# A change to a kernel

A Trainium2 kernel in raw Bass. Each change is traced through the code before it is run; then its result is given, and at the end why.

## The inputs

From the reference program:

~~~python
kernel_name = 'mk_seq_postln_d2_jaxref_r8_4a166e'
~~~

The reference program's inputs, by name, type and shape:

~~~text
L0_attn_hidden: float32 [4, 1024, 128]
L0_attn_norm1_w: float32 [128]
L0_attn_norm2_w: float32 [128]
L0_attn_g_wq: float32 [128, 128]
L0_attn_g_kv_down: float32 [128, 32]
L0_attn_g_k_up: float32 [32, 32]
L0_attn_g_v_up: float32 [32, 32]
L0_attn_g_wo: float32 [128, 128]
L0_attn_l_wq: float32 [128, 128]
L0_attn_l_wk: float32 [128, 32]
L0_attn_l_wv: float32 [128, 32]
L0_attn_l_wo: float32 [128, 128]
L0_ffn_Wg: float32 [128, 8]
L0_ffn_bg: float32 [8]
L0_ffn_W1: float32 [8, 128, 512]
L0_ffn_b1: float32 [8, 512]
L0_ffn_W2: float32 [8, 512, 128]
L0_ffn_b2: float32 [8, 128]
L1_attn_W_q: float32 [128, 64]
L1_attn_W_k: float32 [128, 64]
L1_attn_W_v: float32 [128, 64]
L1_attn_W_o: float32 [64, 128]
L1_ffn_wqkv: float32 [2, 128, 1536]
L1_ffn_q_scale: float32 [2, 64]
L1_ffn_k_scale: float32 [2, 64]
L1_ffn_wo: float32 [2, 512, 128]
L1_ffn_ln_g: float32 [2, 128]
L1_ffn_ln_b: float32 [2, 128]
L1_ffn_w1: float32 [2, 128, 682]
L1_ffn_b1: float32 [2, 682]
L1_ffn_w2: float32 [2, 341, 128]
L1_ffn_b2: float32 [2, 128]
~~~

## The kernel

This version passes the check below. Parts that the changes do not touch are left out, as marked.

~~~python
import numpy as np
import concourse.bass as bass
from concourse import mybir
from concourse.alu_op_type import AluOpType as ALU
from contextlib import ExitStack
ACT = mybir.ActivationFunctionType
AX = mybir.AxisListType.X
F32, F16, BF16, I32 = mybir.dt.float32, mybir.dt.float16, mybir.dt.bfloat16, mybir.dt.int32
B, S, D = 4, 1024, 128
NT = S // 128
H, KV, HD = 16, 4, 8
GQ = H // KV
LAT = 32
WIN = 32
PAD = WIN
E, HF = 8, 512
HC = HF // 128
HL = 64
NH, DH, W2 = 8, 64, 64
INNER = NH * DH
DEPTH = 2
HID = int(D * 4 * 2 / 3)
# ... lines 23 to 29 stand in the diff
    t = {}
    t["c_ident"] = np.eye(128, dtype=f)
    loc = np.zeros((128, 128), np.float16)
    kk = np.arange(64)[None, :]
    qq = np.arange(WIN)[:, None]
# ... lines 35 to 40 stand in the diff
    ok = (il <= jl) & (jl <= il + W2)
    later = np.where(ok, 0.0, -1e30).astype(f)
    early = np.concatenate([later[64:], later[:64]])
    first = np.concatenate([later[64:], np.full((64, 64), -1e30, f)])
    t["c_win"] = np.stack([np.concatenate([first, later], 1), np.concatenate([early, later], 1)], 1)
    for name, base in (("g", 1000000.0), ("l", 10000.0)):
# ... lines 47 to 55 left out
    base = ((half + f(0.4 * DH)) / f(1.4 * DH)).astype(f)
    power = ((pos - f(S // 2)) / f(W2 // 2)).astype(f)
    sc = (base[None, :] ** power[:, None]).astype(f)
    c, s = np.cos(fr), np.sin(fr)
    cc, ss, scc = (np.concatenate([a, a], 1) for a in (c, s, sc))
    sg = np.concatenate([-ss[:, :DH // 2], ss[:, DH // 2:]], 1)
# ... lines 62 to 68 left out
    def add(self, kind, *key):
        k = self.next[kind] % self.size[kind]
        self.next[kind] += 1
        n = self.used.get((kind, k), 0)
        self.used[(kind, k)] = n + 1
        assert key not in self.at, key
        self.at[key] = (kind, k, n)
def attention_units(half):
    return [(g, kc, jp) for g in range(KV) for kc in range(4 * half + 4) for jp in range(2)]
def front_labels():
    out = []
    def add(label, pe=0.0, alone=0.0, act=0.0, dve=0.0):
        out.append((label, (pe, max(pe, alone), act, dve)))
    for a in range(2):
# ... lines 83 to 110 left out
        else:
# ... lines 112 to 120 left out
            add(("At", 1, 1), 0.7, 1.5, 0.6)
            add(("wo", 1, 1), 1.5, 2.5, 0, 0.7)
# ... lines 123 to 140 stand in the diff
    for n, p, d, a, v in (("lq", 2, 3, 1, 1.3), ("lk", 2, 3, 1, 2.5), ("lkv", 3.4, 4.5, 0.7, 2.5), ("lv", 2.9, 3, 1, 3),
                          ("lM", 1.7, 1.8, 0, 3), ("ls", 2, 3.5, 0, 1.3), ("lo", 13, 14, 0, 1.2), ("loT", 1.9, 3.3, 1, 0), ("lwo", 2, 4, 0, 1.3)):
# ... lines 143 to 148 left out
    def add(label, pe=0.0, alone=0.0, act=0.0, dve=0.0):
        out.append((label, (pe, max(pe, alone), act, dve)))
# ... lines 151 to 218 left out
def order():
# ... lines 220 to 224 left out
    while at["F"] < B * len(FRONT) or at["B"] < B * len(BACK):
# ... lines 226 to 244 left out
        start, _, who = min((o for o in options if o[0] <= soonest + 0.05), key=lambda o: o[1])
# ... lines 246 to 259 left out
def plan():
# ... lines 261 to 264 left out
    for b in range(B):
        for label, _ in FRONT:
            key = (b, *label)
            n, rest = label[0], label[1:]
            if n == "S":
                half, g, kc, jp = rest
                t.add("D", *key)
# ... lines 272 to 285 stand in the diff
                t.add("B", b, "f" + n, *rest)
            elif n in ("s", "p"):
# ... lines 288 to 290 left out
            elif n == "o":
                t.add("B", b, "fo", rest[0], rest[1] - 3)
            elif n == "t":
# ... lines 294 to 300 stand in the diff
    with ctx:
        def sb(name, shape, dt=F32):
            return ctx.enter_context(nc.sbuf_tensor(name, shape, dt))
        ident = sb("ident", [128, 128])
# ... lines 305 to 308 left out
        tri = sb("tri", [128, 128])
# ... lines 310 to 312 left out
        w_ao = [sb("wo_global", [128, 128]), sb("wo_local", [128, 128])]
# ... lines 314 to 320 stand in the diff
        wqkv = sb("wqkv", [128, DEPTH, 3 * INNER])
        wo = sb("wo", [128, DEPTH, 4, 128])
        w1 = sb("w1", [128, DEPTH, 2 * HID])
# ... lines 324 to 330 stand in the diff
        xT = sb("xT", [128, PAD + S])
        st_a = sb("st_a", [128, 160])
        st_m = sb("st_m", [128, 160])
        st_i = sb("st_i", [128, 160], I32)
        st_y = sb("st_y", [128, 160])
# ... lines 336 to 342 stand in the diff
        Nb = sb("Nb", [128, NT, 128])
# ... lines 344 to 358 left out
        def carve(ar, shape, dt=F32):
            n = int(np.prod(shape[1:]))
            size = {F32: 4, F16: 2}[dt]
            words = (n * size + 31) // 32 * 8
            v = ar[0][0:shape[0], ar[1]:ar[1] + words]
            if dt is F16:
                v = v.bitcast(F16)
            v = v[:, 0:n]
            ar[1] += words
            assert ar[1] * 4 <= ar[2], ar[1] * 4
            names = "abcde"[:len(shape) - 1]
            if len(shape) > 2:
                v = v.rearrange(f"p ({' '.join(names)}) -> p {' '.join(names)}", **{c: s for c, s in zip(names[1:], shape[2:])})
            return v
        fa = arena("front_arena", 46 * 1024 + 128)
# ... lines 374 to 378 left out
        fa[1] = 0
        P = [carve(fa, [128, 1024]) for _ in range(PRING)]
        OT = carve(fa, [128, KV, 512])
        At = carve(fa, [128, NT // 2, 128])
# ... lines 383 to 385 left out
        values_at = fa[1]
        Vaug = carve(fa, [128, NT, KV, 32])
# ... lines 388 to 395 stand in the diff
        lone = carve(fa, [HL, S])
        lkt = carve(fa, [128, NT, HL])
        lvt = carve(fa, [128, NT, HL])
        lM = carve(fa, [HL, NT, HL])
# ... lines 400 to 407 left out
        V = [carve(ba, [128, INNER]) for _ in range(VRING)]
# ... lines 409 to 415 left out
        GL = [carve(ba, [128, 512]) for i in range(2)]
        PD = [ctx.enter_context(nc.psum_tensor(f"PD{i}", [128, 1024], F32)) for i in range(2)]
# ... lines 418 to 423 stand in the diff
                sems[name] = ctx.enter_context(nc.semaphore("s_" + name))
            return sems[name]
        def slot(*key):
            kind, k, n = tk.at[key]
            return banks[kind][k][:, :]
        def fill(pe, *key):
            kind, k, n = tk.at[key]
            if n:
                pe.wait_ge(sg(f"free_{kind}{k}"), n)
            return banks[kind][k][:, :]
        def is_free(eng, *key):
            kind, k, n = tk.at[key]
            eng.wait_ge(sg(f"free_{kind}{k}"), n + 1)
        def filled(*key):
            kind, k, n = tk.at[key]
            return sg(f"full_{kind}{k}")
        def read(eng, *key):
            kind, k, n = tk.at[key]
            eng.wait_ge(sg(f"full_{kind}{k}"), n + 1)
            return banks[kind][k][:, :]
        def freed(*key):
            kind, k, n = tk.at[key]
            return sg(f"free_{kind}{k}")
        def of_tile(name, k, *rest):
            return (k // (DEPTH * NT), name, k // NT % DEPTH, k % NT, *rest)
        def front_at(b, *label):
            return b * len(FRONT) + F_AT[label]
# ... lines 451 to 470 left out
        first, second = [], []
        def ld(dst, src, into=first):
            into.append((dst, src))
# ... lines 474 to 487 left out
        ld(w_ao[0][:, :], A["L0_attn_g_wo"])
        ld(w_ao[1][:, :], A["L0_attn_l_wo"])
# ... lines 490 to 496 stand in the diff
        ld(lwo[:, :], A["L1_attn_W_o"], second)
        ld(raw["win"], A["c_win"], second)
# ... lines 499 to 526 left out
        with nc.Block() as block:
            @block.sync
            def _(sp):
                def load_x(b):
                    src = batch(x_in, b)
# ... lines 532 to 563 stand in the diff
                            for t in range(NT):
# ... lines 565 to 569 left out
                                before = V[(k - 1) % VRING][64:128, :] if t > 0 else V[k % VRING][0:64, :]
                                sp.dma_start(Vsh[k % VRING][64:128, :], before).then_inc(sg(f"v_shift{k % VRING}"), 16)
                                sp.dma_start(Vsh[k % VRING][0:64, :], V[k % VRING][0:64, :]).then_inc(sg(f"v_shift{k % VRING}"), 16)
                        dst = batch(x_out, b)
                        for h in range(2):
                            yield back_at(b, "fin", h)
                            sp.wait_ge(sg("final"), 2 * b + h + 1)
                            for u in range(4):
                                for T in (2 * h, 2 * h + 1):
                                    sp.dma_start(dst[u, :, T], Nv[32 * u:32 * u + 32, T]).then_inc(sg("x_out"), 16)
                interleave(front(), back())
                sp.wait_ge(sg("x_out"), 256 * B)
            @block.tensor
            def _(pe):
# ... lines 584 to 660 left out
                def merged(*parts):
                    todo = [p for p in parts]
                    due = [next(p, None) for p in todo]
                    while any(d is not None for d in due):
                        k = min((d, j) for j, d in enumerate(due) if d is not None)[1]
                        yield due[k]
                        due[k] = next(todo[k], None)
                def local_half(b, half):
                    for g in range(KV):
# ... lines 670 to 675 left out
                        for u8 in range(8):
                            for w in range(2):
                                t0 = 64 * (8 * half + u8) + 32 * w
                                rows = slice(32 * g, 32 * g + 32)
# ... lines 680 to 703 left out
                def front():
# ... lines 705 to 709 left out
                    for b in range(B):
                        for a in range(2):
# ... lines 712 to 733 left out
                            for i in range(2):
# ... lines 735 to 741 left out
                                ins.then_inc(filled(b, "qT", a, i), 1)
# ... lines 743 to 746 left out
                            ins.then_inc(filled(b, "kT", a), 1)
                            if a == 0:
                                for half in range(2):
                                    steps = merged(global_units(b, half), out_heads(b, 0)) if half else global_units(b, half)
# ... lines 751 to 764 left out
                        if b == 0:
# ... lines 766 to 798 stand in the diff
                        for t in range(NT):
                            ins = pe.transpose(p[0:E, 128 * t:128 * t + 128], gates[:, t, :], ident[:, :])
                        ins.then_inc(filled(b, "GT"), 1)
                        yield front_at(b, "b2")
                        is_free(pe, b, "GT")
                        p = fill(pe, b, "b2")
# ... lines 805 to 825 stand in the diff
                    is_free(pe, b, "toT", 3)
                    def project(name, w):
# ... lines 828 to 831 left out
                        ins.then_inc(filled(b, name), 1)
# ... lines 833 to 841 left out
                    ins.then_inc(filled(b, "lkv"), 1)
# ... lines 843 to 849 left out
                    ins.then_inc(filled(b, "lM"), 1)
# ... lines 851 to 1050 left out
            def _(act):
                def out_xT(b, i):
                    yield front_at(b, "toT", i)
                    p = read(act, b, "toT", i)
                    act.activation(xT[:, PAD:PAD + S], p, ACT.Copy).then_inc(freed(b, "toT", i), 1)
# ... lines 1056 to 1077 left out
                def merged(*parts):
                    todo = [p for p in parts]
                    due = [next(p, None) for p in todo]
                    while any(d is not None for d in due):
                        k = min((d, j) for j, d in enumerate(due) if d is not None)[1]
                        yield due[k]
                        due[k] = next(todo[k], None)
                def front():
                    act.wait_ge(sg("zeros"), ZEROS)
                    for b in range(B):
                        for a in range(2):
                            yield from out_xT(b, a)
                            for i in range(2):
# ... lines 1091 to 1096 left out
                                act.activation(QK[:, 4 * i:4 * i + 4, :], p[:, :, 0:160], ACT.Copy).then_inc(freed(b, "qkv", a, i), 1)
                            if a == 1:
# ... lines 1099 to 1104 left out
                                ins.then_inc(freed(b, "vwin"), 1)
                            yield front_at(b, "split", a, 0)
                            act.wait_ge(sg("qn"), 2 * b + a + 1)
                            for s in range(2):
                                act.activation(Qs[:, :, :, :, s, :].rearrange("p t j g d -> p (t j) g d"),
                                               QR[:, :, 0:128].rearrange("p t (j g d) -> p t j g d", j=GQ, g=KV),
                                               ACT.Copy).then_inc(sg("q_hi"), 1)
                            for i in range(2):
                                yield front_at(b, "qT", a, i)
                                p = read(act, b, "qT", a, i).bitcast(F16).rearrange("p (j n) -> p j n", j=2)
                                act.activation(QT[:, 2 * i:2 * i + 2, :], p, ACT.Copy).then_inc(freed(b, "qT", a, i), 1)
                            if a == 0:
                                yield from merged(numerators(b, 0), numerators(b, 1), out_heads(b, 0, 0), out_heads(b, 0, 1))
                            else:
# ... lines 1119 to 1128 stand in the diff
                            act.wait_ge(sg("l_min"), 3 * b + i + 1)
                            act.activation(lm[i], lm[i], ACT.Exp).then_inc(sg("l_exp"), 1)
                        yield front_at(b, "lv")
                        p = read(act, b, "lv")
                        act.activation(lvT, p[0:HL, :], ACT.Copy).then_inc(freed(b, "lv"), 1)
                        yield front_at(b, "loT")
                        p = read(act, b, "loT")
                        act.activation(lOT, p[0:HL, :], ACT.Copy).then_inc(freed(b, "loT"), 1)
# ... lines 1137 to 1156 stand in the diff
                    if name == "xF" and l:
# ... lines 1158 to 1162 left out
                    act.activation(hT[64:128, 512 * h + 1:512 * h + 1 + n], p[64:128, 0:n], ACT.Copy).then_inc(freed(b, "f" + name, l, h), 1)
                def feed_forward(b, l, h):
# ... lines 1165 to 1173 left out
                    act.activation(xTb[:, :], p, ACT.Copy).then_inc(freed(b, "fnF", l, h), 1)
                    for c, (c0, m) in enumerate(CH):
# ... lines 1176 to 1180 left out
                        act.activation(GL[k % 2][0:m, :], p[0:m, :], ACT.Gelu,
                                       bias=fb1[0:m, l, 1, c:c + 1]).then_inc(freed(b, "fw1g", l, h, c), 1)
                def exps(b, l, t, r):
# ... lines 1184 to 1188 left out
                    for h in range(4 * r, 4 * r + 4):
                        c = 128 * (h - 4 * r)
                        ins = act.activation(fP[:, h, :], p[:, c:c + 128], ACT.Exp,
                                             bias=fnm[:, h:h + 1], accum_out=fden[:, h:h + 1])
                    ins.then_inc(freed(b, "fs", l, t, r), 1)
                def square(b, l, t, s):
# ... lines 1195 to 1280 left out
            def _(dve):
                chain = [0]
                def link(ins):
                    chain[0] += 1
                    ins.then_inc(sg("dve_chain"), 1)
                    dve.wait_ge(sg("dve_chain"), chain[0])
                counts = {}
                def signals(ins, name):
                    counts[name] = counts.get(name, 0) + 1
                    ins.then_inc(sg(name), 1)
                    dve.wait_ge(sg(name), counts[name])
# ... lines 1292 to 1294 left out
                def frees(ins, *key):
                    ins.then_inc(freed(*key), 1)
                    is_free(dve, *key)
# ... lines 1298 to 1307 left out
                def layer_norm(b, name):
                    yield front_at(b, name, 0)
                    X = XX[b % 2]
# ... lines 1311 to 1319 left out
                def merged(*parts):
                    todo = [p for p in parts]
                    due = [next(p, None) for p in todo]
                    while any(d is not None for d in due):
                        k = min((d, j) for j, d in enumerate(due) if d is not None)[1]
                        yield due[k]
                        due[k] = next(todo[k], None)
# ... lines 1327 to 1384 left out
                    frees(dve.tensor_tensor(R[:, 4 * half:4 * half + 4, :], base_[:, 4 * half:4 * half + 4, :], p, ALU.add), b, "wo", a, half)
# ... lines 1386 to 1397 left out
                def global_heads(b, half):
                    for i in range(2):
# ... lines 1400 to 1408 left out
                        dve.sem_inc(freed(b, "Ot", half, i), 1)
                    signal("A")
                    yield from project_heads(b, 0, half)
                def local_heads(b, half):
# ... lines 1413 to 1428 left out
                    dve.sem_inc(freed(b, "Ot1", half), 1)
                    signal("A")
# ... lines 1431 to 1440 stand in the diff
                    yield front_at(b, "gate", 1)
                    dve.wait_ge(sg("g_exp"), b + 1)
# ... lines 1443 to 1446 left out
                    rk = rank[:, :].unsqueeze(1).to_broadcast([128, NT, E])
                    for k in range(2):
                        yield front_at(b, "gate", 2 + k)
                        link(dve.tensor_reduce(one, lg, AX, ALU.max))
# ... lines 1451 to 1482 stand in the diff
                    pq = read(dve, b, "lq")[0:HL, :]
# ... lines 1484 to 1507 left out
                    dve.sem_inc(freed(b, "lM"), 1)
                    yield front_at(b, "ls")
                    p = read(dve, b, "ls").rearrange("p (t n) -> p t n", t=NT)
                    frees(dve.tensor_tensor(lA, p, tri[:, :].unsqueeze(1).to_broadcast([128, NT, 128]), ALU.mult), b, "ls")
# ... lines 1512 to 1516 left out
                    frees(dve.tensor_tensor(lO, p[:, :, 0:HL], per_token(HL), ALU.mult), b, "lo")
# ... lines 1518 to 1520 left out
                    frees(dve.tensor_tensor(R[:, :, :], XX[b % 2][:, :, :], p, ALU.add), b, "lwo")
                def front():
                    dve.memset(U[64:96, 2, :], 1.0).then_inc(sg("zeros"), 1)
                    dve.wait_ge(sg("zeros"), ZEROS)
                    dve.wait_ge(sg("weights1"), 16 * len(first))
# ... lines 1526 to 1533 left out
                    dve.sem_inc(freed("w_down"), 1)
# ... lines 1535 to 1538 left out
                    dve.sem_inc(freed("w_kv"), 1)
                    for b in range(B):
# ... lines 1541 to 1546 left out
                        yield from layer_norm(b, "x1")
# ... lines 1548 to 1553 stand in the diff
                        yield from layer_norm(b, "x3")
# ... lines 1555 to 1672 left out
                def back():
# ... lines 1674 to 1696 left out
                    dve.sem_inc(freed("w_b1"), 1)
                    for b in range(B):
                        yield back_at(b, "in")
                        dve.wait_ge(sg("src"), 5 * b + 5)
                        dve.tensor_copy(Xb[:, :, :], XX[b % 2][:, :, :]).then_inc(sg("x_taken"), 1)
# ... lines 1702 to 1706 left out
            def _(pool):
                def front():
                    yield front_at(0, "nrm", 0)
                    pool.memset(xT[:, 0:PAD], 0.0).then_inc(sg("zeros"), 1)
# ... lines 1711 to 1716 stand in the diff
                            yield front_at(b, "nrm", 0)
# ... lines 1718 to 1734 left out
                        pool.wait_ge(sg("set"), 6 * b + 4)
# ... lines 1736 to 1741 stand in the diff
                    while any(d is not None for d in due):
                        k = min((d, j) for j, d in enumerate(due) if d is not None)[1]
                        yield due[k]
                        due[k] = next(todo[k], None)
# ... lines 1746 to 1775 left out
def kernel(**inputs):
# ... lines 1777 to 1779 left out
    arrays, handles = {}, {}
# ... lines 1781 to 1789 stand in the diff
    given["L1_ffn_b1"] = np.ascontiguousarray(b1.reshape(DEPTH, 2, len(CH), 128).transpose(3, 0, 1, 2))
# ... lines 1791 to 1799 left out
~~~

## The check

Each version is built for the chip and then run in the instruction-level simulator with its race detector on. The run must end, and the outputs must be finite and agree with the reference within bounds. A version can fail by a data race, a semaphore race, a deadlock, NaN or inf, wrong values, a read of memory that it has not written, or a refusal by the build. The simulator fills memory that was never written with NaN and refuses most reads of bytes that still belong to an earlier tile.

## Change 1, to the kernel above

~~~diff
--- before.py
+++ after.py
@@ -23,7 +23,10 @@
 CH = [(c * 128, min(128, HID - c * 128)) for c in range((HID + 127) // 128)]
 VRING = 3
 PRING = 4
-WRING = 2
+WRING = 6
+SLOTS = 2 * NT + E - 1
+PAIRS = (SLOTS + 1) // 2
+ROW = HF + HC * 128 + HC
 INV_SQRT_HD = 1.0 / float(np.sqrt(np.float32(HD)))
 def constant_tables():
     f = np.float32
@@ -35,6 +38,8 @@
     ok = (kk <= qq + WIN) & (qq + WIN - kk < WIN)
     loc[:WIN] = np.tile(np.where(ok, 0.0, -30000.0), (1, 2))
     t["c_local"] = loc
+    before = np.where(np.arange(E)[None, :] < np.arange(E)[:, None], 128.0, 0.0)
+    t["c_route"] = np.concatenate([128.0 * np.arange(SLOTS), before.ravel()]).astype(f)
     t["c_tri"] = (np.arange(128)[:, None] <= np.arange(128)[None, :]).astype(f)
     jl = np.arange(128)[:, None]
     il = np.arange(64)[None, :]
@@ -123,18 +128,28 @@
     add(("x1", 0), 0, 6, 0, 6)
     add(("x1", 1), 0, 4.5, 0, 4.5)
     add(("toT", 2), 2, 3, 1.1)
-    for i in range(2 * E + 1):
-        for k in range(2):
-            if i < 2 * E:
-                add(("h", i, k), 1.9, 1.9, 1.4)
-            if i == 0:
-                for s in range(2):
-                    add(("gate", 2 * k + s), 0.5, 0.5, 0, 1.5)
-            if i > 0:
-                add(("eo", i - 1, 2 * k), 1, 1)
-                add(("eo", i - 1, 2 * k + 1), 1, 1, 0, 0.7)
-    add(("GT",), 1, 3, 1)
-    add(("b2",), 2, 4, 0, 1.3)
+    add(("gate", 0), 0.5, 2, 0, 1)
+    add(("gate", 1), 0, 2, 0, 1)
+    add(("gate", 2), 0, 1.5, 0, 1.5)
+    add(("gate", 3), 0, 2, 0, 2)
+    add(("rk",), 0.8, 1.5)
+    add(("GT",), 1, 2.5, 1)
+    add(("b2",), 2, 3, 0, 1.3)
+    add(("slots",), 0, 4, 0, 4)
+    for t in range(NT):
+        add(("sc", t), 0, 3)
+    add(("sT", 0), 1, 2, 1)
+    for i in range(PAIRS):
+        if i in (2, 6):
+            add(("sT", (i + 2) // 4), 1, 1, 1)
+        add(("h", i), 2, 2, 2.9)
+        if i:
+            add(("eo", i - 1), 1, 1, 0, 0.4)
+    add(("eo", PAIRS - 1), 0.5, 4, 0, 0.4)
+    for t in range(NT):
+        add(("ga", t), 0, 3)
+    add(("cmb", 0), 0, 2, 0, 2)
+    add(("cmb", 1), 0, 2, 0, 2)
     add(("x2", 0), 0, 5, 0, 5)
     add(("x2", 1), 0, 4.5, 0, 4.5)
     add(("toT", 3), 2, 3, 1.1)
@@ -272,14 +287,12 @@
                 if kc == 0 and jp == 1:
                     t.add("H", b, "O", half, g)
             elif n in ("toT", "qkv", "vwin", "qT", "kT", "S1", "O1", "Ot", "Ot1", "h", "GT", "b2", "lq", "lk", "lkv", "lv",
-                       "ls", "lo", "loT", "lwo", "At", "wo"):
+                       "ls", "lo", "loT", "lwo", "At", "wo", "sT"):
                 t.add("D", *key)
-            elif n == "lM":
+            elif n in ("lM", "rk", "eo"):
                 t.add("H", *key)
             elif n == "gate" and rest == (0,):
                 t.add("H", b, "gate")
-            elif n == "eo" and rest[1] == 0:
-                t.add("H", b, "eo", rest[0])
         for label, _ in BACK:
             n, rest = label[0], label[1:]
             if n in ("xF", "hF", "hB", "nF", "w1g", "w1a", "w2", "wo"):
@@ -294,7 +307,7 @@
                 t.add("B", b, "ft", rest[0], rest[1] - 1, rest[2])
     return t
 ORDER = order()
-ZEROS = 6
+ZEROS = 7
 def build(nc, A):
     tk = plan()
     ctx = ExitStack()
@@ -314,7 +327,6 @@
         wgate = sb("wgate", [128, E])
         bgate = sb("bgate", [128, E])
         rank = sb("rank", [128, E])
-        b1 = sb("b1", [128, E, HC])
         b2m = sb("b2m", [E, 128])
         lw = sb("lw", [128, 3, HL])
         lwo = sb("lwo", [HL, 128])
@@ -324,7 +336,8 @@
         fb1 = sb("fb1", [128, DEPTH, 2, len(CH)])
         w2 = sb("w2", [128, DEPTH, len(CH), 128])
         xpos = sb("xpos", [128, DEPTH, NT, 2, 2, DH])
-        W12 = [sb(f"W12_{i}", [128, HF + HC * 128]) for i in range(WRING)]
+        route = sb("route", [128, SLOTS + E * E])
+        W12 = [sb(f"W12_{i}", [128, ROW])[:, :] for i in range(2)]
         XX = [sb(f"X{i}", [128, NT, 128]) for i in range(2)]
         R = sb("R", [128, NT, 128])
         N = sb("N", [128, NT, 128])
@@ -336,7 +349,14 @@
         st_t = sb("st_t", [128, 160])
         rden = sb("rden", [128, 64])
         gates = sb("gates", [128, NT, E])
-        gtmp = [sb(f"gtmp{i}", [128, NT, E]) for i in range(4)]
+        tiles, base = (sb(n, [128, E]) for n in ("tiles", "base"))
+        place = sb("place", [128, 2 * NT])
+        place_i = sb("place_i", [128, 2 * NT], I32)
+        place_t = sb("place_t", [128, 2 * NT], I32)
+        rows = sb("rows", [128, 2 * NT], I32)
+        of_slot = sb("of_slot", [1, SLOTS])
+        expert = sb("expert", [1, SLOTS], I32)
+        share = sb("share", [128, 2, NT])
         gone = [sb(f"gone{i}", [128, NT]) for i in range(3)]
         Xb = sb("Xb", [128, NT, 128])
         Rb = sb("Rb", [128, NT, 128])
@@ -388,8 +408,20 @@
         fa[1] = values_at
         Vwin = carve(fa, [128, 16, KV, 2, 16])
         fa[1] = 0
-        hbuf = [carve(fa, [128, HC, 512]) for _ in range(3)]
+        xs = carve(fa, [128, SLOTS, 128])
+        xsT_at = fa[1]
+        Y12 = carve(fa, [128, 2 * NT, 128])
+        fa[1] = xsT_at
+        xsT = [carve(fa, [128, 8 * 128]) for _ in range(2)]
+        hbuf_at = fa[1]
         GT = carve(fa, [E, S])
+        fa[1] = hbuf_at
+        hbuf = [carve(fa, [128, 2, HC, 128]) for _ in range(2)]
+        W12 += [carve(fa, [128, ROW]) for _ in range(WRING - 2)]
+        gtmp = [carve(fa, [128, NT, E]) for _ in range(4)]
+        pick = carve(fa, [128, 2, NT, E])
+        part = carve(fa, [128, 2, NT, E])
+        ones_m = carve(fa, [128, 128])
         fa[1] = 0
         lqT, lvT, lkT = (carve(fa, [HL, S]) for _ in range(3))
         lm = [carve(fa, [HL, S]) for _ in range(2)] + [carve(fa, [128, NT * HL])]
@@ -418,6 +450,8 @@
         PH = [ctx.enter_context(nc.psum_tensor("PH0", [128, 512], F32))]
         PB = [ctx.enter_context(nc.psum_tensor(f"PB{i}", [128, 512], F32)) for i in range(3)]
         banks = {"D": PD, "H": PH, "B": PB}
+        x_rows = nc.dram_tensor("x_rows", (128 * SLOTS, 128), F32).ap()
+        y_rows = nc.dram_tensor("y_rows", (128 * SLOTS, 128), F32).ap()
         sems = {}
         def sg(name):
             if name not in sems:
@@ -490,7 +524,7 @@
         ld(wgate[:, :], A["L0_ffn_Wg"], second)
         ld(bgate[:, :], A["L0_ffn_bg"].partition_broadcast(128), second)
         ld(rank[:, :], A["c_rank"].partition_broadcast(128), second)
-        ld(b1[:, :, :], A["L0_ffn_b1"], second)
+        ld(route[:, :], A["c_route"].partition_broadcast(128), second)
         ld(b2m[:, :], A["L0_ffn_b2"], second)
         for i, n in enumerate(("L1_attn_W_q", "L1_attn_W_k", "L1_attn_W_v")):
             ld(lw[:, i, :], A[n], second)
@@ -532,32 +566,47 @@
                     for u in range(4):
                         for T in range(4):
                             sp.dma_start(Xv[b % 2][32 * u:32 * u + 32, T], src[u, :, T]).then_inc(sg(f"x_in{b % 2}"), 16)
-                def load_expert(e):
-                    sp.dma_start(W12[e % WRING][:, :], A["W12"][e]).then_inc(sg(f"w_in{e % WRING}"), 16)
+                def load_experts(i):
+                    for j in range(2 * i, min(2 * i + 2, SLOTS)):
+                        e = sp.value_load(expert[0:1, j:j + 1], min_val=0, max_val=E - 1)
+                        sp.dma_start(W12[j % WRING], A["W12"][bass.ds(e, 1)].rearrange("o p n -> (o p) n")).then_inc(sg(f"w_in{j % WRING}"), 16)
+                x_slots, y_slots = (r.rearrange("(p t) d -> p t d", t=SLOTS) for r in (x_rows, y_rows))
                 def front():
                     for b in range(B):
                         if b == 0:
                             yield front_at(b, "nrm", 0)
                             load_x(b)
+                            sp.wait_ge(sg("zeros"), ZEROS)
+                            sp.dma_start(x_rows.rearrange("(p t) d -> p t d", t=SLOTS),
+                                         Nb[:, 0:1, :].to_broadcast([128, SLOTS, 128])).then_inc(sg("x_zero"), 16)
                             for dst, s in first:
                                 sp.dma_start(dst, s).then_inc(sg("weights1"), 16)
                             for dst, s in second:
                                 sp.dma_start(dst, s).then_inc(sg("weights2"), 16)
-                        yield front_at(b, "vwin")
-                        for e in range(WRING):
-                            if b:
-                                read(sp, b - 1, "eo", 2 * (E - WRING + e) + 1)
-                            load_expert(e)
                         if b + 1 < B:
                             yield front_at(b, "x1", 0)
                             if b:
                                 sp.wait_ge(sg("x_taken"), 2 * b)
                                 read(sp, b - 1, "fxF", 0, 1)
                             load_x(b + 1)
-                        for e in range(WRING, E):
-                            yield front_at(b, "h", 2 * (e - WRING) + 3, 0)
-                            read(sp, b, "eo", 2 * (e - WRING) + 1)
-                            load_expert(e)
+                        yield front_at(b, "slots")
+                        sp.wait_ge(sg("experts"), b + 1)
+                        for i in range(WRING // 2):
+                            load_experts(i)
+                        yield front_at(b, "sT", 0)
+                        sp.wait_ge(sg("x_rows"), 256 * (b + 1))
+                        for i in range(3):
+                            n = min(8, SLOTS - 8 * i)
+                            sp.dma_start(xs[:, 8 * i:8 * i + n, :], x_slots[:, 8 * i:8 * i + n, :]).then_inc(sg(f"xs_in{i}"), 16)
+                        for i in range(PAIRS):
+                            yield front_at(b, "eo", i)
+                            if i + WRING // 2 < PAIRS:
+                                read(sp, b, "eo", i)
+                                load_experts(i + WRING // 2)
+                            if i % 2:
+                                is_free(sp, b, "eo", i)
+                                n = min(4, SLOTS - 2 * i + 2)
+                                sp.dma_start(y_slots[:, 2 * i - 2:2 * i - 2 + n, :], xs[:, 2 * i - 2:2 * i - 2 + n, :]).then_inc(sg("y_rows"), 16)
                 def back():
                     for b in range(B):
                         for l in range(DEPTH):
@@ -766,33 +815,13 @@
                             pe.wait_ge(sg("weights2"), 16 * len(second))
                         to_t(b, 2, XX[b % 2], as_is)
                         is_free(pe, b, "toT", 2)
-                        for i in range(2 * E + 1):
-                            if i < 2 * E:
-                                e, hb = divmod(i, 2)
-                                for k in range(2):
-                                    yield front_at(b, "h", i, k)
-                                    if hb == 0 and k == 0:
-                                        pe.wait_ge(sg(f"w_in{e % WRING}"), 16 * (E // WRING * b + e // WRING + 1))
-                                    p = fill(pe, b, "h", i, k)
-                                    for c in range(2):
-                                        hc = 2 * k + c
-                                        ins = pe.matmul(p[:, 512 * c:512 * c + 512], W12[e % WRING][:, 128 * hc:128 * hc + 128],
-                                                        xT[:, PAD + 512 * hb:PAD + 512 * hb + 512], start=True, stop=True)
-                                    ins.then_inc(filled(b, "h", i, k), 1)
-                                    if i == 0 and k == 0:
-                                        yield front_at(b, "gate", 0)
-                                        p = fill(pe, b, "gate")
-                                        for t in range(NT):
-                                            ins = pe.matmul(p[:, E * t:E * t + E], xT[:, PAD + 128 * t:PAD + 128 * t + 128], wgate[:, :], start=True, stop=True)
-                                        ins.then_inc(filled(b, "gate"), 1)
-                                    if i:
-                                        for j in range(2):
-                                            yield front_at(b, "eo", i - 1, 2 * k + j)
-                                            second_layer(b, i - 1, 2 * k + j)
-                            else:
-                                for t in range(4):
-                                    yield front_at(b, "eo", i - 1, t)
-                                    second_layer(b, i - 1, t)
+                        yield front_at(b, "gate", 0)
+                        p = fill(pe, b, "gate")
+                        for t in range(NT):
+                            ins = pe.matmul(p[:, E * t:E * t + E], xT[:, PAD + 128 * t:PAD + 128 * t + 128], wgate[:, :], start=True, stop=True)
+                        ins.then_inc(filled(b, "gate"), 1)
+                        yield front_at(b, "rk")
+                        count_ahead(b)
                         yield front_at(b, "GT")
                         pe.wait_ge(sg("gates"), b + 1)
                         p = fill(pe, b, "GT")
@@ -805,21 +834,52 @@
                         for t in range(NT):
                             ins = pe.matmul(p[:, 128 * t:128 * t + 128], GT[:, 128 * t:128 * t + 128], b2m[:, :], start=True, stop=True)
                         ins.then_inc(filled(b, "b2"), 1)
+                        yield from experts(b)
                         yield from linear_attention(b)
-                def second_layer(b, i, t):
-                    e, hb = divmod(i, 2)
-                    if t == 0:
-                        fill(pe, b, "eo", i)
-                        for k in range(2):
-                            is_free(pe, b, "h", i, k)
-                    p = slot(b, "eo", i)
-                    hv = hbuf[i % 3]
-                    for c in range(HC):
-                        ins = pe.matmul(p[:, 128 * t:128 * t + 128], hv[:, c, 128 * t:128 * t + 128],
-                                        W12[e % WRING][:, HF + 128 * c:HF + 128 * c + 128],
-                                        start=(c == 0), stop=(c == HC - 1))
-                    if t == 3:
+                def count_ahead(b):
+                    pe.wait_ge(sg("chosen"), b + 1)
+                    p = fill(pe, b, "rk")
+                    both = gtmp[3].rearrange("p t e -> p (t e)")
+                    pe.matmul(p[:, 0:NT * E], tri[:, :], both, start=True, stop=False, skip_group_check=True)
+                    for t in range(NT):
+                        mine = both[:, E * t:E * t + E]
+                        if t < NT - 1:
+                            later = p[:, E * (t + 1):E * NT].rearrange("p (t e) -> p t e", e=E)
+                            pe.matmul(later, ones_m, mine.unsqueeze(1).to_broadcast([128, NT - 1 - t, E]),
+                                      start=False, stop=(t == NT - 2), skip_group_check=True)
+                        ins = pe.matmul(p[:, E * NT:E * NT + E], ones_m, mine, start=(t == 0), stop=(t == NT - 1), skip_group_check=True)
+                    ins.then_inc(filled(b, "rk"), 1)
+                def rows_turned(b, i):
+                    yield front_at(b, "sT", i)
+                    pe.wait_ge(sg(f"xs_in{i}"), 16 * (b + 1))
+                    p = fill(pe, b, "sT", i)
+                    for t in range(min(8, SLOTS - 8 * i)):
+                        ins = pe.transpose(p[:, 128 * t:128 * t + 128], xs[:, 8 * i + t, :], ident[:, :])
+                    ins.then_inc(filled(b, "sT", i), 1)
+                def first_products(b):
+                    for i in range(PAIRS):
+                        yield front_at(b, "h", i)
+                        p = fill(pe, b, "h", i).rearrange("p (a c n) -> p a c n", a=2, c=HC)
+                        is_free(pe, b, "sT", i // 4)
+                        for j in range(2 * i, min(2 * i + 2, SLOTS)):
+                            loads = (SLOTS - j % WRING + WRING - 1) // WRING
+                            pe.wait_ge(sg(f"w_in{j % WRING}"), 16 * (loads * b + j // WRING + 1))
+                            for c in range(HC):
+                                ins = pe.matmul(p[:, j % 2, c, :], W12[j % WRING][:, 128 * c:128 * c + 128],
+                                                xsT[j // 8 % 2][:, 128 * (j % 8):128 * (j % 8) + 128], start=True, stop=True)
+                        ins.then_inc(filled(b, "h", i), 1)
+                def second_products(b):
+                    for i in range(PAIRS):
+                        yield front_at(b, "eo", i)
+                        p = fill(pe, b, "eo", i)
+                        is_free(pe, b, "h", i)
+                        for j in range(2 * i, min(2 * i + 2, SLOTS)):
+                            for c in range(HC):
+                                ins = pe.matmul(p[:, 128 * (j % 2):128 * (j % 2) + 128], hbuf[i % 2][:, j % 2, c, :],
+                                                W12[j % WRING][:, HF + 128 * c:HF + 128 * c + 128], start=(c == 0), stop=(c == HC - 1))
                         ins.then_inc(filled(b, "eo", i), 1)
+                def experts(b):
+                    yield from merged(rows_turned(b, 0), rows_turned(b, 1), rows_turned(b, 2), first_products(b), second_products(b))
                 def linear_attention(b):
                     yield front_at(b, "toT", 3)
                     to_t(b, 3, XX[b % 2], in_order)
@@ -1119,10 +1179,12 @@
                                 yield from merged(local_numerators(b, 0), local_numerators(b, 1))
                         if b == 0:
                             act.wait_ge(sg("weights2"), 16 * len(second))
-                        yield from merged(out_xT(b, 2), gate_exp(b), gelus(b))
+                        yield from out_xT(b, 2)
+                        yield from gate_exp(b)
                         yield front_at(b, "GT")
                         p = read(act, b, "GT")
                         act.activation(GT, p[0:E, :], ACT.Copy).then_inc(freed(b, "GT"), 1)
+                        yield from merged(rows_turned(b, 0), rows_turned(b, 1), rows_turned(b, 2), gelus(b))
                         yield from out_xT(b, 3)
                         for i, n in enumerate(("lq", "lk", "lkv")):
                             yield front_at(b, n)
@@ -1137,20 +1199,27 @@
                 def gate_exp(b):
                     yield front_at(b, "gate", 1)
                     act.wait_ge(sg("g_lg"), b + 1)
-                    act.activation(gtmp[1][:, :, :], gtmp[0][:, :, :], ACT.Exp).then_inc(sg("g_exp"), 1)
+                    act.activation(gtmp[1], gtmp[0], ACT.Exp).then_inc(sg("g_exp"), 1)
+                def rows_turned(b, i):
+                    yield front_at(b, "sT", i)
+                    n = 128 * min(8, SLOTS - 8 * i)
+                    p = read(act, b, "sT", i)
+                    if i == 2:
+                        read(act, b, "h", 3)
+                    act.activation(xsT[i % 2][:, 0:n], p[:, 0:n], ACT.Copy).then_inc(freed(b, "sT", i), 1)
                 def gelus(b):
-                    for i in range(2 * E):
-                        e, hb = divmod(i, 2)
-                        for k in range(2):
-                            yield front_at(b, "h", i, k)
-                            if i >= 3 and k == 0:
-                                read(act, b, "eo", i - 3)
-                            p = read(act, b, "h", i, k)
-                            for c in range(2):
-                                hc = 2 * k + c
-                                ins = act.activation(hbuf[i % 3][:, hc, :], p[:, 512 * c:512 * c + 512], ACT.Gelu_apprx_tanh,
-                                                     bias=b1[:, e, hc:hc + 1])
-                            ins.then_inc(freed(b, "h", i, k), 1)
+                    for i in range(PAIRS):
+                        yield front_at(b, "h", i)
+                        if i == 0:
+                            read(act, b, "b2")
+                        if i >= 2:
+                            read(act, b, "eo", i - 2)
+                        p = read(act, b, "h", i).rearrange("p (a c n) -> p a c n", a=2, c=HC)
+                        for j in range(2 * i, min(2 * i + 2, SLOTS)):
+                            for c in range(HC):
+                                ins = act.activation(hbuf[i % 2][:, j % 2, c, :], p[:, j % 2, c, :], ACT.Gelu_apprx_tanh,
+                                                     bias=W12[j % WRING][:, HF + HC * 128 + c:HF + HC * 128 + c + 1])
+                        ins.then_inc(freed(b, "h", i), 1)
                 def to_hT(b, name, l, h):
                     yield back_at(b, name, l, h)
                     p = read(act, b, "f" + name, l, h)
@@ -1431,10 +1500,12 @@
                     yield from project_heads(b, 1, half)
                 def gate(b):
                     yield front_at(b, "gate", 0)
+                    ins = dve.memset(ones_m, 1.0)
                     p = read(dve, b, "gate")[:, 0:NT * E].rearrange("p (t e) -> p t e", t=NT)
                     bc = lambda v: v.unsqueeze(2).to_broadcast([128, NT, E])
-                    lg, pr, c0_, c1_ = (g[:, :, :] for g in gtmp)
+                    lg, pr, c0_, both = gtmp
                     one = gone[0][:, :]
+                    link(ins)
                     frees(dve.tensor_tensor(lg, p, bgate[:, :].unsqueeze(1).to_broadcast([128, NT, E]), ALU.add), b, "gate")
                     link(dve.tensor_reduce(one, lg, AX, ALU.max))
                     signals(dve.tensor_tensor(lg, lg, bc(one), ALU.subtract), "g_lg")
@@ -1451,32 +1522,60 @@
                         link(dve.tensor_tensor(c0_, lg, bc(one), ALU.is_equal))
                         link(dve.tensor_tensor(c0_, c0_, rk, ALU.mult))
                         link(dve.tensor_reduce(one, c0_, AX, ALU.max))
-                        link(dve.tensor_tensor(c0_, c0_, bc(one), ALU.is_equal))
+                        link(dve.tensor_tensor(pick[:, k], c0_, bc(one), ALU.is_equal))
                         if k == 0:
-                            link(dve.tensor_copy(c1_, c0_))
-                            link(dve.scalar_tensor_tensor(out=lg, in0=c0_, scalar=-2.0, in1=lg, op0=ALU.mult, op1=ALU.add))
+                            link(dve.scalar_tensor_tensor(out=lg, in0=pick[:, 0], scalar=-2.0, in1=lg, op0=ALU.mult, op1=ALU.add))
                         else:
-                            link(dve.tensor_tensor(c1_, c1_, c0_, ALU.add))
-                    link(dve.tensor_tensor(pr, pr, c1_, ALU.mult))
+                            signals(dve.tensor_tensor(both, pick[:, 0], pick[:, 1], ALU.add), "chosen")
+                    link(dve.tensor_tensor(pr, pr, both, ALU.mult))
                     link(dve.tensor_reduce(one, pr, AX, ALU.add))
                     link(dve.tensor_scalar(one, one, 1e-8, None, ALU.add))
                     link(dve.reciprocal(gone[1][:, :], one))
                     signals(dve.tensor_tensor(gates[:, :, :], pr, bc(gone[1][:, :]), ALU.mult), "gates")
-                def experts(b):
-                    for i in range(2 * E):
-                        e, hb = divmod(i, 2)
-                        yield front_at(b, *(("h", i + 2, 0) if i < 2 * E - 2 else ("eo", i, 3)))
-                        p = read(dve, b, "eo", i)
-                        for t in range(4):
-                            tt = 4 * hb + t
-                            acc = XX[b % 2] if e == 0 else R
-                            ins = dve.scalar_tensor_tensor(out=R[:, tt, :], in0=p[:, 128 * t:128 * t + 128],
-                                                           scalar=gates[:, tt, e:e + 1], in1=acc[:, tt, :],
-                                                           op0=ALU.mult, op1=ALU.add)
-                        frees(ins, b, "eo", i)
+                def tokens_to_slots(b):
                     yield front_at(b, "b2")
                     p = read(dve, b, "b2").rearrange("p (t n) -> p t n", t=NT)
-                    frees(dve.tensor_tensor(R[:, :, :], R[:, :, :], p, ALU.add), b, "b2")
+                    frees(dve.tensor_tensor(R[:, :, :], XX[b % 2][:, :, :], p, ALU.add), b, "b2")
+                    yield front_at(b, "slots")
+                    p = read(dve, b, "rk")
+                    steps, before = route[:, 0:SLOTS], route[:, SLOTS:].rearrange("p (a c) -> p a c", a=E)
+                    c0_, ahead = gtmp[2], gtmp[0]
+                    square = c0_.rearrange("p t e -> p (t e)").rearrange("p (a c) -> p a c", a=E)
+                    link(dve.tensor_tensor(square, p[:, NT * E:NT * E + E].unsqueeze(2).to_broadcast([128, E, E]),
+                                           steps[:, 0:E].unsqueeze(1).to_broadcast([128, E, E]), ALU.is_gt))
+                    link(dve.tensor_reduce(tiles[:, :], square, AX, ALU.add))
+                    link(dve.tensor_tensor(square, before, tiles[:, :].unsqueeze(1).to_broadcast([128, E, E]), ALU.mult))
+                    link(dve.tensor_reduce(base[:, :], square, AX, ALU.add))
+                    frees(dve.tensor_tensor(ahead, p[:, 0:NT * E].rearrange("p (t e) -> p t e", t=NT),
+                                            base[:, :].unsqueeze(1).to_broadcast([128, NT, E]), ALU.add), b, "rk")
+                    link(dve.tensor_tensor(part, pick, ahead.unsqueeze(1).to_broadcast([128, 2, NT, E]), ALU.mult))
+                    link(dve.tensor_reduce(place[:, :], part.rearrange("p k t e -> p (k t) e"), AX, ALU.add))
+                    link(dve.tensor_scalar(place_i[:, :], place[:, :], -1.0, None, ALU.add))
+                    dve.tensor_scalar(place[:, :], place[:, :], float(SLOTS), float(-SLOTS), ALU.mult, ALU.add)
+                    link(dve.tensor_scalar(place_t[:, :], place_i[:, :], 7, None, ALU.logical_shift_right))
+                    signals(dve.scalar_tensor_tensor(out=rows[:, :], in0=place_t[:, :], scalar=1.0 - 128 * SLOTS, in1=place[:, :],
+                                                     op0=ALU.mult, op1=ALU.add), "rows")
+                    started = N[0:1, 0:2, :].rearrange("p a c -> p (a c)")[:, 0:SLOTS * (E - 1)].rearrange("p (a c) -> p a c", a=SLOTS)
+                    link(dve.tensor_tensor(started, base[0:1, 1:E].unsqueeze(1).to_broadcast([1, SLOTS, E - 1]),
+                                           steps[0:1, :].unsqueeze(2).to_broadcast([1, SLOTS, E - 1]), ALU.is_le))
+                    link(dve.tensor_reduce(of_slot[:, :], started, AX, ALU.add))
+                    signals(dve.tensor_copy(expert[:, :], of_slot[:, :]), "experts")
+                    link(dve.tensor_tensor(part, pick, gates[:, :, :].unsqueeze(1).to_broadcast([128, 2, NT, E]), ALU.mult))
+                    link(dve.tensor_reduce(share[:, :, :], part, AX, ALU.add))
+                def experts(b):
+                    for i in range(PAIRS):
+                        n = min(2, SLOTS - 2 * i)
+                        yield front_at(b, "eo", i)
+                        p = read(dve, b, "eo", i)[:, 0:128 * n].rearrange("p (t n) -> p t n", t=n)
+                        dve.tensor_copy(xs[:, 2 * i:2 * i + n, :], p).then_inc(freed(b, "eo", i), 1)
+                    for h in range(2):
+                        yield front_at(b, "cmb", h)
+                        dve.wait_ge(sg(f"y_in{h}"), 128 * (b + 1))
+                        for k in range(2):
+                            for t in range(4 * h, 4 * h + 4):
+                                ins = dve.scalar_tensor_tensor(out=R[:, t, :], in0=Y12[:, 2 * t + k, :], scalar=share[:, k, t:t + 1],
+                                                               in1=R[:, t, :], op0=ALU.mult, op1=ALU.add)
+                            link(ins)
                 def linear_attention(b):
                     yield front_at(b, "lq")
                     dve.memset(lone, 1.0)
@@ -1548,6 +1647,7 @@
                         if b == 0:
                             dve.wait_ge(sg("weights2"), 16 * len(second))
                         yield from gate(b)
+                        yield from tokens_to_slots(b)
                         yield from experts(b)
                         yield from layer_norm(b, "x2")
                         yield from linear_attention(b)
@@ -1711,6 +1811,7 @@
                     pool.memset(hT[:, :], 0.0).then_inc(sg("zeros"), 1)
                     pool.memset(ones[:, :], 1.0).then_inc(sg("zeros"), 1)
                     pool.memset(minus_half[:, :], -0.5).then_inc(sg("zeros"), 1)
+                    pool.memset(Nb[:, 0, :], 0.0).then_inc(sg("zeros"), 1)
                     pool.memset(fkT.rearrange("p a b c d -> p (a b c d)"), 0.0).then_inc(sg("zeros"), 1)
                     for b in range(B):
                         if b:
@@ -1736,6 +1837,22 @@
                         pool.memset(Vwin[64:128, :, :, 1, HD:HD + 1], 1.0).then_inc(sg("set"), 1)
                         pool.wait_ge(sg("set"), 6 * b + 5)
                         pool.memset(Vwin[0:WIN, 0:1, :, 0, HD:HD + 1], 0.0).then_inc(sg("set"), 1)
+                        for t in range(NT):
+                            yield front_at(b, "sc", t)
+                            if t == 0:
+                                if b == 0:
+                                    pool.wait_ge(sg("x_zero"), 16)
+                                pool.wait_ge(sg("rows"), b + 1)
+                            for k in range(2):
+                                pool.indirect_dma_start(x_rows, bass.IndirectOffsetOnAxis(ap=rows[:, NT * k + t:NT * k + t + 1], axis=0),
+                                                        XX[b % 2][:, t, :], None).then_inc(sg("x_rows"), 16)
+                        for t in range(NT):
+                            yield front_at(b, "ga", t)
+                            if t == 0:
+                                pool.wait_ge(sg("y_rows"), 16 * (PAIRS // 2) * (b + 1))
+                            for k in range(2):
+                                pool.indirect_dma_start(Y12[:, 2 * t + k, :], None, y_rows,
+                                                        bass.IndirectOffsetOnAxis(ap=rows[:, NT * k + t:NT * k + t + 1], axis=0)).then_inc(sg(f"y_in{t // 4}"), 16)
                 def merged(*parts):
                     todo = [p for p in parts]
                     due = [next(p, None) for p in todo]
@@ -1781,9 +1898,9 @@
     given = {n: np.ascontiguousarray(inputs[n]) for n in _INS}
     for n in ("L0_attn_g_wq", "L0_attn_l_wq"):
         given[n] = np.ascontiguousarray(given[n].reshape(D, KV, GQ, HD).transpose(0, 2, 1, 3).reshape(D, H * HD))
-    first, second = given.pop("L0_ffn_W1"), given.pop("L0_ffn_W2")
-    given["W12"] = np.ascontiguousarray(np.concatenate([first, second.reshape(E, HC, 128, D).transpose(0, 2, 1, 3).reshape(E, 128, HC * D)], 2))
-    given["L0_ffn_b1"] = np.ascontiguousarray(given["L0_ffn_b1"].reshape(E, HC, 128).transpose(2, 0, 1))
+    first, second, bias = (given.pop(f"L0_ffn_{n}") for n in ("W1", "W2", "b1"))
+    given["W12"] = np.ascontiguousarray(np.concatenate([first, second.reshape(E, HC, 128, D).transpose(0, 2, 1, 3).reshape(E, 128, HC * D),
+                                                         bias.reshape(E, HC, 128).transpose(0, 2, 1)], 2))
     given["L1_ffn_ln_g"], given["L1_ffn_ln_b"] = (np.ascontiguousarray(given[n].T) for n in ("L1_ffn_ln_g", "L1_ffn_ln_b"))
     b1 = np.zeros((DEPTH, 2, len(CH) * 128), np.float32)
     b1[:, :, :HID] = given["L1_ffn_b1"].reshape(DEPTH, 2, HID)
~~~

### Trace

1. The hunks in order.
- Constants: WRING 2 to 6, SLOTS = 16+8-1 = 23, PAIRS = 12, ROW = 512+512+4 = 1028.
- Tables: `c_route` holds 23 + 64 floats.
- Labels and plan: gate, rk, GT, b2, slots, sc, sT, h, eo, ga, cmb. `sT` and `h` go to D banks, `rk` and `eo` to H.
- ZEROS 6 to 7.
- Buffers: `b1` dropped; `route`, `tiles`, `base`, `place*`, `rows`, `expert`, `share` added. The front arena is recarved, and two DRAM row buffers are added.
- SP: zero fill of `x_rows`, expert loads by register, `xs` loads, `y_rows` stores.
- PE: `count_ahead`, `rows_turned`, and the two products over pairs.
- ACT: turned rows and gelus per pair.
- DVE: gate with `pick`, `tokens_to_slots`, slot copies, the combine.
- Pool: one memset, 16 scatters and 16 gathers per batch.
- Host: bias joined to W12.

2. Arena space. Limit 46*1024+128 = 47232 bytes. `xs` is 23*128*4 = 11776. Two `xsT` add 8192, giving 19968. Two `hbuf` of 4096 give 28160. Each arena W12 is 4112, rounded to 4128; four give 44672. `gtmp` adds 4*256, giving 45696; `pick` 512 gives 46208; `part` 512 gives 46720; `ones_m` 512 gives 47232. The assert is `<=`, so it fits exactly. `Y12` ends at 19968, exactly over `xsT`. Outside the arena, the removed `gtmp` (1024) and `b1` (128) outweigh `route` (348) and the small tiles.

3. Zeros. One pool memset of `Nb[:, 0, :]` is added and ZEROS goes from 6 to 7, so the count matches. Could the back part write Nb while the `x_zero` DMA reads it? Pool waits `x_zero` 16 before its first scatter. Batch 0's scatters feed `xs`, then PE, then DVE, and the back part starts on `src` 5 after that. Ordered.

4. W12 semaphores. Loads per batch for residue r are (23-r+5)//6: 4 for r = 0 to 4, 3 for r = 5. Slot j = 22 has r = 4, needing 4b+4 loads. That matches. Ring reuse: `load_experts(i+3)` writes the slots of pair i after `read(sp, b, "eo", i)`, which means PE finished both products of pair i. The ACT bias read of the same slots precedes, because PE waited `is_free(pe, b, "h", i)`. For b = 1, the first loads wait on `experts`, behind DVE's consumption of batch 0's last eo.

5. Row semaphores. `x_rows`: 16 scatters of 16 make 256, and SP waits 256(b+1). `y_rows`: i = 1,3,...,11 make six stores, and Pool waits 96(b+1). The last has n = min(4, 23-22+2) = 3, slots 20 to 22. `y_in{h}`: 8 gathers make 128, as waited.

6. Could the DVE copy into `xs` of pair i overtake its transpose? `eo` i needs `h` i, which needs `is_free(... "sT", i // 4)`, which follows the transposes. Closed. `xsT[0]` is rewritten at sT 2 after `read(act, b, "h", 3)`, and slots 0 to 7 are pairs 0 to 3. Closed. `hbuf` over GT: ACT reads full of `b2` before pair 0, so PE has finished with GT.

7. Bank order. D takes sT0, h0, h1, sT1, h2, ..., with ACT freeing each in label order. H takes gate, rk, then eo 0 to 11. `rk` is freed in `tokens_to_slots`, before eo 0. No cycle is visible.

8. Slot arithmetic. With p0 = place-1, `rows` = 23*p0 + (p0>>7)*(1-128*23), which is (p0 mod 128)*23 + slot. The layout `(p t) d` with t = 23 agrees. Tiles count `total > 128k`, at most 23 in sum. `started` uses 23*7 = 161 of 256 columns. All of it presumes correct counts in rk.

9. Counts in rk, one PSUM bank. The first matmul, `pe.matmul(p[:, 0:NT * E], tri[:, :], both, start=True, stop=False`, writes columns 0 to 63 and sets their bits. At t = 0, `later` is columns 8 to 63, start=False: it adds the tile 0 sums correctly. Then the totals go to `p[:, E * NT:E * NT + E]`, columns 64 to 71, with `start=(t == 0)`, true.
Does that start touch only its eight columns? As the Trainium skill's page "PSUM — Partial Sum Buffer" states, a first-of-group matmul clears the written bits of the whole 2 KiB bank in the quadrants it writes, keeping the data. All four quadrants are written here. So the bits of columns 0 to 63 are now clear while their group is still open.

10. At t = 1, `later` is columns 16 to 63 with `start=False`. Its bits are clear, so it overwrites: the triangular ranks and tile 0's sums vanish for token tiles 2 to 7. At t = 2 columns 24 to 63 have their bits set and add. At t = 6 columns 56 to 63 add the last time. Tiles 0 and 1 stay right, since nothing later writes columns 0 to 15. Tile 2 holds only tile 1's column sums, and tile 7 the sums of tiles 1 to 6. Totals accumulate correctly, since no later start occurs.
`skip_group_check=True` on each of these matmuls silences a check and does not change bits.

11. Consequence. In tile 2 every token choosing expert e has `ahead` = base[e] + colsum1[e], the same number. All of them get one row; on the chip the scatter keeps one, and the gather hands all of them that row's expert output. Six of eight token tiles are affected. Rows normally stay within range, since the lost terms only lower counts; `x_rows` was zeroed, so values stay finite. A zero sum with base 0 would give row -1 territory, but 128 tokens with two picks each make that unlikely.
Could the collision show as a data race between scatters of different t? Those scatters are unordered and can now hit the same row. Whether the detector resolves dynamic rows is not shown, so wrong values is the firmer reading.

12. Remaining places. The gate's `memset(ones_m)` is linked before `chosen`. DVE reads one PSUM operand per instruction. `place` rewritten in place follows the linked `place_i`; the next link comes after it on the same in-order engine. The combine reads `share` after linked writes.

13. Weighing. Space, ring counts and buffer reuse close. The bank-wide clear by the totals' start is certain on every schedule, since TensorE writes PSUM in issue order. The forecast is finite but wrong outputs, with a race report on colliding scatter rows as the lesser possibility.

Verdict before the run: it gives wrong values (chance of passing: 12 in 100).

### Result

The version failed with a data race.

~~~text
RaceCondition: Single-core race (core 0)
WRITE(x_rows) without proper synchronization with prior op WRITE(x_rows) that updates s_x_rows to 48, but this WRITE only waited on s_x_rows >= 0. Both are SDMA packets (numbered per (queue, engine) ring, over the whole run, in the order their producers registered them): prior is packet #2 on SWDGE queue 0 (qPoolDynamic) engine 2; current is packets on SWDGE queue 0 (qPoolDynamic) engines 0,1,2,4,5,7,8,9,10,11,12,14,15 (#4 on engine 0): one is a single packet on engine 2 and the other is sprayed over several engines, of which that one is not known to move, alone, the bytes both touch, so no ri [cut]
Prior Instruction I-24201 :  PL DMACopy out=[dt.float32@x_rows_set:[[128, 2944], [1, 128]]] in=[dt.float32@X0_set+128:[[1024, 128], [1, 128]], dt.int32@rows_set+1:[[16, 128], [1, 1]], R[Pool_last_index_24199]] queue=qPoolDynamic mode=Copy oob_is_err=True cce_op=AluOpType.bypass single_packet=False ant_dge_precooked=False  update:S[s_x_rows]+=16
Current Instruction I-24207 :  PL DMACopy out=[dt.float32@x_rows_set:[[128, 2944], [1, 128]]] in=[dt.float32@X0_set+256:[[1024, 128], [1, 128]], dt.int32@rows_set+2:[[16, 128], [1, 1]], R[Pool_last_index_24205]] queue=qPoolDynamic mode=Copy oob_is_err=True cce_op=AluOpType.bypass single_packet=False ant_dge_precooked=False  update:S[s_x_rows]+=16
~~~

## Trying a fix

Steps 9 to 11 found it: the totals' `start=(t == 0)` spoils later ranks. The message (text cut) shows the `x_rows` collision: I-24201 scatters `rows_set+1`, tile 1, `k` 0, reaching 48; I-24207 scatters `rows_set+2`, tile 2, having waited only on 0.

~~~diff
--- before.py
+++ after.py
@@ -848,5 +848,5 @@
                             pe.matmul(later, ones_m, mine.unsqueeze(1).to_broadcast([128, NT - 1 - t, E]),
                                       start=False, stop=(t == NT - 2), skip_group_check=True)
-                        ins = pe.matmul(p[:, E * NT:E * NT + E], ones_m, mine, start=(t == 0), stop=(t == NT - 1), skip_group_check=True)
+                        ins = pe.matmul(p[:, E * NT:E * NT + E], ones_m, mine, start=False, stop=(t == NT - 1), skip_group_check=True)
                     ins.then_inc(filled(b, "rk"), 1)
                 def rows_turned(b, i):
~~~

The `tri` matmul's start alone now clears the bank. Columns 64 to 71 stay clear until the first totals matmul, which overwrites; every later one adds, and columns 0 to 63 keep their sums. Ranks within an expert become distinct, so all 16 scatters hit disjoint rows and need no order. No count or space changes. What remains is a fault the early stop hid, in expert loads, gathers or arena reuse; none shows in the printed lines. Chance of passing: 85 in 100.

The patched version passed the check.

The run bears out the diagnosis: clearing one start flag makes the version pass, so the `x_rows` report is gone and the values agree. The patched version was not run on a chip. The patch cures the fault, adds no wait or order, and gives up no overlap and no part of the change. The scatters are as unordered as before, and now write distinct rows. The printed lines show no other place to mend.

## Why change 1 failed

The rule that decides the case is on the skill page "PSUM — Partial Sum Buffer", and step 9 applies it. Before the change nothing rested on such counts: every expert ran on all tokens, and no row index or scatter existed. A chip would meet the fault too: the totals' start clears the open group's bits there, and the ranks come out wrong with no error raised.

The trace in hindsight. Steps 9 and 10 found the real cause. Step 11 went wrong, and step 13 ranked on it: "Whether the detector resolves dynamic rows is not shown, so wrong values is the firmer reading." It gave little weight to a collision which the same step had just derived.

The check runs the program in the simulator with its race detector on, so row values exist when each scatter issues. The patched version passes with its scatters just as unordered, so the detector does tell distinct rows from shared ones. The Pool scatter loop issues 16 `indirect_dma_start` calls per batch, with no wait between them. The skill page on DMA says that nothing orders DMAs across the 16 engines. Rows shared between tiles are thus unordered writes to `x_rows`, met before any output is compared.

Step 11 also never compared tile 2's row with the rows of other tiles. Tile 1 holds base[e] + colsum0[e] + 1 up to base[e] + colsum0[e] + colsum1[e]. Tile 2's base[e] + colsum1[e] lies among them when colsum1[e] > colsum0[e]. Otherwise, if colsum1[e] is above 0, it lies among tile 0's base[e] + 1 up to base[e] + colsum0[e]. Either way the overlap is across scatters and not only inside one.

Step 3 closed on `src` reaching 5, whose increments are left out, so that order was not fully shown. The byte sums and semaphore counts recount correctly.

To carry over. When two accumulation groups share a PSUM bank and quadrant, check that neither group's start falls while the other is still open, even if their columns are disjoint. If one does and the sums feed row indices, follow the bad indices into unordered scatters, where colliding rows are a race before they are wrong values.
